# A change to a kernel

A Trainium2 kernel in Tile for eight cores. Each change is traced through the code before it is run; then its result is given, and at the end why.

## The inputs

From the reference program:

~~~python
kernel_name = 'mk_adaln_ffn_d1_seqx_r8_3f3190'
~~~

The reference program's inputs, by name, type and shape, before any split over the cores:

~~~text
x: bfloat16 [8, 256, 128]
cond_8: bfloat16 [8, 8]
L0_cond_skill_gate: bfloat16 [8, 128, 512]
L0_cond_skill_up: bfloat16 [8, 128, 512]
L0_cond_skill_down: bfloat16 [8, 512, 128]
L0_cond_shared_gate: bfloat16 [128, 512]
L0_cond_shared_up: bfloat16 [128, 512]
L0_cond_shared_down: bfloat16 [512, 128]
L0_ffn_shared_w1: bfloat16 [256, 128]
L0_ffn_shared_w2: bfloat16 [128, 256]
L0_ffn_expert_w1: bfloat16 [8, 256, 128]
L0_ffn_expert_w2: bfloat16 [8, 128, 256]
L0_ffn_router_w: bfloat16 [8, 128]
L0_ffn_ln_gamma: bfloat16 [128]
L0_ffn_ln_beta: bfloat16 [128]
~~~

## The kernel

This version passes the check below.

~~~python
from concourse import bass, mybir
from concourse.libnrt import ArmIdentity
from concourse.masks import make_identity
from concourse.kernels.custom_comms.operand import get_peer_info
BF = mybir.dt.bfloat16
F32 = mybir.dt.float32
U32 = mybir.dt.uint32
ACT = mybir.ActivationFunctionType
ALU = mybir.AluOpType
AX = mybir.AxisListType
ENG = mybir.EngineType
CORES = ("core_a", "core_b", "hbm")
def input_shard_spec():
    return {
        "x": (CORES, None, None),
        "cond_8": (CORES, None),
        "L0_ffn_expert_w1": (CORES, None, None),
        "L0_ffn_expert_w2": (CORES, None, None),
        "L0_ffn_shared_w1": (CORES, None),
        "L0_ffn_shared_w2": (CORES, None),
    }
def kernel(tc, ins, outs):
    nc = tc.nc
    ins = {k: v[:] for k, v in ins.items()}
    out = outs[0][:]
    PE, V, S, G, SP = nc.tensor, nc.vector, nc.scalar, nc.gpsimd, nc.sync
    skill = [ins["L0_cond_skill_" + n] for n in ("gate", "up", "down")]
    shared = [ins["L0_cond_shared_" + n] for n in ("gate", "up", "down")]
    arms = {}
    for k in range(128):
        a = ArmIdentity(k, n=128)
        arms[a.logical] = a
    with (
        tc.sbuf_pool(name="c", bufs=1) as cp,
        tc.sbuf_pool(name="w", bufs=4) as wp,
        tc.psum_pool(name="ps", bufs=2) as ps,
        tc.psum_pool(name="pa", bufs=1) as pa,
    ):
        wall = cp.tile([128, 8, 512], BF, name="wall")
        wall2 = cp.tile([128, 8, 64], BF, name="wall2")
        wloc = cp.tile([128, 512], BF, name="wloc")
        wloc2 = cp.tile([128, 64], BF, name="wloc2")
        osb = [cp.tile([128, 128], BF, name=f"osb{t}") for t in range(2)]
        gath = [cp.tile([32, 8, 4, 128], BF, name=f"gath{t}") for t in range(2)]
        own = cp.tile([32, 4, 128], BF, name="own")
        lg = cp.tile([128, 8], BF, name="lg")
        x_sb = cp.tile([128, 256], BF, name="x_sb")
        raw = cp.tile([128, 768], BF, name="raw")
        mw = [[cp.tile([128, 512], BF, name=f"m{m}{n}") for n in "gud"] for m in range(3)]
        rw = cp.tile([128, 128], BF, name="rw")
        gam = cp.tile([128, 128], BF, name="gam")
        bet = cp.tile([128, 128], BF, name="bet")
        one = cp.tile([128, 128], BF, name="one")
        sm = cp.tile([128, 4], F32, name="sm")
        ident = cp.tile([128, 128], BF, name="ident")
        ident2 = cp.tile([128, 128], BF, name="ident2")
        iota = cp.tile([128, 8], U32, name="iota")
        mhalf = cp.tile([128, 1], F32, name="mhalf")
        warm = cp.tile([128, 1], F32, name="warm")
        qa = cp.tile([128, 768], BF, name="qa")
        qb = cp.tile([128, 768], BF, name="qb")
        wz = cp.tile([128, 512], BF, name="wz")
        cn = cp.tile([128, 4], F32, name="cn")
        sel = cp.tile([128, 3, 2, 128], BF, name="sel")
        with tc.manual_schedule(engines={ENG.PE, ENG.DVE, ENG.Activation, ENG.Pool, ENG.SP}):
            make_identity(nc, ident[:])
            G.iota(iota[:], [[1, 8]], base=0, channel_multiplier=0)
            G.memset(mhalf[:], -0.5)
            G.dma_start(out=raw[0:32, 512:640], in_=ins["L0_ffn_shared_w1"])
            G.dma_start(out=raw[32:48, 512:768], in_=ins["L0_ffn_shared_w2"])
            SP.dma_start(out=lg[:], in_=ins["cond_8"].broadcast_to([128, 8]))
            SP.dma_start(out=x_sb[:], in_=ins["x"][0].rearrange("(p t) d -> p (t d)", t=2))
            SP.dma_start(out=raw[:, 0:256], in_=ins["L0_ffn_expert_w1"][0].rearrange("(p j) d -> p (j d)", j=2))
            SP.dma_start(out=mw[2][0][:], in_=shared[0])
            SP.dma_start(out=raw[:, 256:512], in_=ins["L0_ffn_expert_w2"][0])
            SP.dma_start(out=mw[2][1][:], in_=shared[1])
            V.memset(warm[:], 0.0)
            V.memset(wz[:].bitcast(U32), 0)
            V.memset(raw[0:32, 640:768], 0.0)
            V.memset(cn[:, 0:1], 0.5 / 256)
            V.memset(cn[:, 1:2], -0.5 / 256)
            V.memset(cn[0:32, 0:1], 0.5 / 128)
            V.memset(cn[0:32, 1:2], -0.5 / 128)
            V.memset(sm[:], 0.0)
            V.memset(one[:], 1.0)
            V.memset(sel[:].bitcast(U32), 0)
            V.memset(bet[:].bitcast(U32), 0)
            V.memset(rw[:].bitcast(U32), 0)
            V.memset(qa[:, 512:768].bitcast(U32), 0)
            V.memset(qb[:, 512:768].bitcast(U32), 0)
            cctx = tc.collective(
                replica_groups=[list(range(8))], shared_outs=[wall[:], wall2[:], gath[0][:], gath[1][:]], sems=4
            )
            with cctx as cc:
                s_w, s_w2, s_o = cc.sems[0], cc.sems[1], cc.sems[2:]
                S.activation(warm[:], warm[:], ACT.Gelu_apprx_tanh)
                mx = cp.tile([128, 8], BF, name="mx")
                ix = cp.tile([128, 8], U32, name="ix")
                df = cp.tile([128, 1], F32, name="df")
                th = cp.tile([128, 1], F32, name="th")
                wt = cp.tile([128, 2], F32, name="wt")
                V.max(out=mx[:], in_=lg[:])
                V.max_index(out=ix[:], in_max=mx[:], in_values=lg[:])
                V.tensor_tensor(out=df[:], in0=mx[:, 0:1], in1=mx[:, 1:2], op=ALU.subtract)
                def skill_src(n, v):
                    src = skill[n][bass.ds(v, 1)]
                    return (
                        src.rearrange("o h i -> (o h) i") if n < 2
                        else src.rearrange("o (p c) h -> (o p) (c h)", c=4)
                    )
                for e, eng in ((0, SP), (1, G)):
                    v = eng.value_load(ix[0:1, e : e + 1], min_val=0, max_val=7)
                    for n in range(3):
                        if e == 0 and n == 2:
                            SP.dma_start(out=rw[0:8, :], in_=ins["L0_ffn_router_w"])
                            SP.dma_start(out=mw[2][2][:], in_=shared[2].rearrange("(p c) h -> p (c h)", c=4))
                        eng.dma_start(out=mw[e][n][:], in_=skill_src(n, v))
                SP.dma_start(out=gam[:], in_=ins["L0_ffn_ln_gamma"].unsqueeze(0).broadcast_to([128, 128]))
                SP.dma_start(out=bet[0:1, :], in_=ins["L0_ffn_ln_beta"].unsqueeze(0))
                wps = pa.tile([128, 512], F32, name="wps", tag="f")
                def spin(n, cols=512):
                    for _ in range(n):
                        PE.matmul(wps[:, :cols], lhsT=wz[:, 0:128], rhs=wz[:, :cols], start=True, stop=True)
                spin(5)
                xT = cp.tile([128, 256], BF, name="xT")
                ptx = pa.tile([128, 2, 128], BF, name="ptx", tag="pt")
                for t in range(2):
                    PE.transpose(ptx[:, t, :], x_sb[:, t * 128 : (t + 1) * 128], ident[:])
                hp = cp.tile([128, 4], F32, name="hp")
                hn = cp.tile([128, 4], F32, name="hn")
                junk = cp.tile([128, 256], BF, name="junk")
                def q_half(lo, hi, c):
                    V.tensor_scalar(hp[:, lo:hi], sm[:, lo:hi], c, 0.5e-5, ALU.mult, ALU.max)
                    V.tensor_scalar(hn[:, lo:hi], sm[:, lo:hi], -c, -0.5e-5, ALU.mult, ALU.min)
                def q_cmp(i, neg, W=V):
                    lo, hi = ((0, 128), (128, 256), (256, 512), (512, 768))[i]
                    P = 48 if i == 3 else 128
                    q, h, op = ((qa, hp, ALU.is_gt), (qb, hn, ALU.is_lt))[neg]
                    W.tensor_scalar(q[:P, lo:hi], raw[:P, lo:hi], h[:P, i : i + 1], h[:P, i : i + 1], op, ALU.mult)
                def q_mm(out_ap, sl, r0=0, r1=128):
                    for k, q in enumerate((qa, qb)):
                        PE.matmul(out_ap, lhsT=q[:, sl], rhs=ident2[:, r0:r1], start=(k == 0), stop=(k == 1))
                y = [pa.tile([128, 128], F32, name=f"y{t}", tag=f"y{t}") for t in range(2)]
                hids = {}
                gps, ups, gas = {}, {}, {}
                def mm_g(m, t):
                    gps[m, t] = gp = ps.tile([128, 4, 128], F32, name="gp", tag="g")
                    for c in range(4):
                        PE.matmul(
                            gp[:, c, :], lhsT=mw[m][0][:, c:512:4], rhs=xT[:, t * 128 : (t + 1) * 128], start=True, stop=True
                        )
                def mm_u(m, t):
                    ups[m, t] = up = (pa if (m, t) == (1, 1) else ps).tile(
                        [128, 4, 128], F32, name="up", tag="f" if (m, t) == (1, 1) else "u"
                    )
                    for c in range(4):
                        PE.matmul(
                            up[:, c, :], lhsT=mw[m][1][:, c:512:4], rhs=xT[:, t * 128 : (t + 1) * 128], start=True, stop=True
                        )
                def gelu(m, t):
                    gas[m, t] = ga = wp.tile([128, 512], BF, name="ga", bufs=6)
                    S.activation(ga[:], gps[m, t][:].rearrange("p a b -> p (a b)"), ACT.Gelu_apprx_tanh)
                def mul(m, t, part=None):
                    if part in (None, 0):
                        hids[m, t] = wp.tile([128, 512], BF, name="hid", bufs=6)
                    c = slice(0, 512) if part is None else slice(part * 256, part * 256 + 256)
                    hv = hids[m, t][:, c]
                    u = ups[m, t][:].rearrange("p a b -> p (a b)")[:, c]
                    if m == 2:
                        V.tensor_tensor(out=hv, in0=gas[m, t][:, c], in1=u, op=ALU.mult)
                    else:
                        V.scalar_tensor_tensor(hv, gas[m, t][:, c], wt[:, m : m + 1], u, ALU.mult, ALU.mult)
                def down(m, t, cs=(0, 1, 2, 3)):
                    for c in cs:
                        k = slice(c * 128, (c + 1) * 128)
                        PE.matmul(
                            y[t][:], lhsT=hids[m, t][:, k], rhs=mw[m][2][:, k],
                            start=(m == 2 and c == 0), stop=(m == 1 and c == 3),
                        )
                V.tensor_scalar(ident2[:], ident[:], 2.0, None, ALU.mult)
                V.tensor_reduce(
                    sm[:, 0:2], raw[:, 0:256].rearrange("p (j d) -> p j d", j=2), AX.X, ALU.add,
                    apply_absolute_value=True,
                )
                for t in range(2):
                    S.copy(
                        xT[:, t * 128 : (t + 1) * 128].rearrange("d (f e q) -> d e q f", f=2, e=2),
                        ptx[:, :, t * 64 : (t + 1) * 64].rearrange("d e (q f) -> d e q f", f=2),
                    )
                S.activation(junk[:], raw[:, 256:512], ACT.Abs, accum_out=sm[:, 2:3])
                S.activation(th[:], df[:], ACT.Tanh, scale=0.5)
                q_half(0, 2, 0.5 / 128)
                q_cmp(0, 0)
                q_cmp(0, 1)
                q_cmp(1, 0)
                q_cmp(1, 1)
                q_half(2, 3, 0.5 / 256)
                q_cmp(2, 0, G)
                mm_g(2, 0)
                gelu(2, 0)
                mm_g(2, 1)
                gelu(2, 1)
                mm_u(2, 0)
                mm_u(2, 1)
                q_cmp(2, 1)
                pq = pa.tile([128, 4, 128], F32, name="pq", tag="pt")
                for j in range(2):
                    q_mm(pq[:, j, :], slice(j * 128, (j + 1) * 128))
                S.copy(wloc[:, 0:256], pq[:, 0:2].rearrange("p a b -> p (a b)"))
                mul(2, 0)
                V.tensor_scalar(wt[:, 0:1], th[:], 0.5, 0.5, ALU.mult, ALU.add)
                V.tensor_scalar(wt[:, 1:2], th[:], -0.5, 0.5, ALU.mult, ALU.add)
                mul(2, 1)
                mm_g(0, 0)
                gelu(0, 0)
                mm_g(0, 1)
                gelu(0, 1)
                mm_u(0, 0)
                mul(0, 0)
                for j in range(2):
                    q_mm(pq[:, 2 + j, :], slice(256 + j, 512, 2))
                S.copy(wloc[:, 256:512], pq[:, 2:4].rearrange("p a b -> p (a b)"))
                inc = cc.remote_dma_broadcast_einops(wall[:], wloc[:], remote_sem=s_w, repeat="R p f -> S p R f")
                mm_g(1, 0)
                gelu(1, 0)
                mm_u(0, 1)
                mul(0, 1, 0)
                mm_g(1, 1)
                gelu(1, 1)
                rwp = pa.tile([128, 8], F32, name="rwp", tag="pt")
                PE.matmul(rwp[:], lhsT=rw[:], rhs=ident[:, 0:8], start=True, stop=True)
                mm_u(1, 0)
                mul(1, 0)
                mul(0, 1, 1)
                mm_u(1, 1)
                rwT = cp.tile([128, 8], BF, name="rwT")
                S.copy(rwT[:], rwp[:])
                S.activation(junk[:48, :], raw[:48, 512:768], ACT.Abs, accum_out=sm[:48, 3:4])
                S.activation(warm[:], warm[:], ACT.Silu)
                down(2, 0)
                down(0, 0)
                down(1, 0)
                down(2, 1)
                down(0, 1)
                st = cp.tile([128, 2, 6], F32, name="st")
                mv = cp.tile([128, 2, 2], F32, name="mv")
                ve = cp.tile([128, 2], F32, name="ve")
                rs = cp.tile([128, 2], F32, name="rs")
                cen = cp.tile([128, 2, 128], BF, name="cen")
                dg = cp.tile([128, 2, 128], BF, name="dg")
                hT = [cp.tile([128, 128], BF, name=f"hT{t}") for t in range(2)]
                gm = cp.tile([128, 2], F32, name="gm")
                oh = cp.tile([128, 2, 8], U32, name="oh")
                dgt = cp.tile([128, 2, 128], BF, name="dgt")
                def ln_stats(t):
                    V.bn_stats(st[:, t, :], y[t][:])
                    V.bn_aggr(mv[:, t, :], st[:, t, :])
                def ln_pow(t):
                    V.tensor_scalar(ve[:, t : t + 1], mv[:, t, 1:2], 1e-5, None, ALU.add)
                    G.tensor_tensor(out=rs[:, t : t + 1], in0=ve[:, t : t + 1], in1=mhalf[:], op=ALU.pow)
                def ln_cen(t):
                    V.scalar_tensor_tensor(cen[:, t, :], y[t][:], mv[:, t, 0:1], gam[:], ALU.subtract, ALU.mult)
                def ln_diag(t):
                    V.tensor_scalar(dg[:, t, :], ident[:], rs[:, t : t + 1], None, ALU.mult)
                pth = {}
                def ln_beta(t):
                    pth[t] = pa.tile([128, 128], F32, name=f"pth{t}", tag=("pt", "y1")[t])
                    PE.matmul(pth[t][:], lhsT=bet[:], rhs=one[:], start=True, stop=False)
                def ln_out(t):
                    p = pth[t]
                    PE.matmul(p[:], lhsT=cen[:, t, :], rhs=dg[:, t, :], start=False, stop=True)
                    (S.copy if t == 0 else V.tensor_copy)(hT[t][:], p[:])
                def router(t):
                    lp = pa.tile([128, 8], F32, name=f"lp{t}", tag="pt")[:]
                    m8, d8, t8, n8, e8 = (cp.tile([128, 8], F32, name=f"{n}{t}") for n in ("m8", "d8", "t8", "n8", "e8"))
                    i8 = cp.tile([128, 8], U32, name=f"i8{t}")
                    ss = cp.tile([128, 2], F32, name=f"ss{t}")
                    PE.matmul(lp, lhsT=hT[t][:], rhs=rwT[:], start=True, stop=True)
                    yield
                    V.max(out=m8[:], in_=lp)
                    yield
                    V.max_index(out=i8[:], in_max=m8[:], in_values=lp)
                    yield
                    V.tensor_tensor(out=d8[:], in0=lp, in1=m8[:, 0:1].broadcast_to([128, 8]), op=ALU.subtract)
                    S.activation(t8[:], d8[:], ACT.Tanh, scale=0.5)
                    yield
                    V.tensor_tensor(out=oh[:, t, :], in0=iota[:], in1=i8[:, 0:1].broadcast_to([128, 8]), op=ALU.is_equal)
                    yield
                    V.tensor_scalar(n8[:], t8[:], -1.0, 1.0, ALU.mult, ALU.add)
                    yield
                    V.reciprocal(n8[:], n8[:])
                    yield
                    V.scalar_tensor_tensor(e8[:], t8[:], 1.0, n8[:], ALU.add, ALU.mult, accum_out=ss[:, 0:1])
                    yield
                    V.reciprocal(gm[:, t : t + 1], ss[:, 0:1])
                    yield
                    V.tensor_scalar(dgt[:, t, :], ident[:], gm[:, t : t + 1], None, ALU.mult)
                    yield
                units = [(0, 1), (2, 3), (4, 5), (6, 7), (8,)]
                sv = {}
                zi = [0]
                def w1_of(e, j):
                    if e == 8:
                        return wsh[:, j * 128 : (j + 1) * 128]
                    return wall[:, e, j * 128 : (j + 1) * 128]
                def w2_of(e, j):
                    if e == 8:
                        return wall2[:, :, 32 + 16 * j : 48 + 16 * j]
                    return wall[:, e, 256 + j * 128 : 384 + j * 128]
                def ffn1(u, t):
                    n = zi[0]
                    zp = (pa if n % 3 == 2 else ps).tile([128, 2, 2, 128], F32, name="zp", tag=("g", "g", "y0")[n % 3])
                    for k, e in enumerate(units[u]):
                        for j in range(2):
                            PE.matmul(zp[:, k, j, :], lhsT=w1_of(e, j), rhs=hT[t][:], start=True, stop=True)
                    zi[0] += 1
                    n = len(units[u])
                    s = wp.tile([128, 2, 2, 128], BF, name="s", bufs=10)
                    for k in (0, 1) if (u, t) == (3, 1) else (slice(0, n),):
                        si, so = zp[:, k], s[:, k]
                        flat = "p b c -> p (b c)" if len(so.shape) == 3 else "p a b c -> p (a b c)"
                        S.activation(so.rearrange(flat), si.rearrange(flat), ACT.Silu)
                    sv[u, t] = s
                fin = {}
                oi = [0]
                def fin_start(t):
                    fin[t] = pa.tile([128, 128], F32, name=f"fin{t}", tag=("f", "pt")[t])
                    PE.matmul(fin[t][:], lhsT=xT[:, t * 128 : (t + 1) * 128], rhs=ident[:], start=True, stop=False)
                def ffn2(u, t):
                    s = sv[u, t]
                    n = oi[0]
                    oi[0] += 1
                    op = (pa if n % 3 == 2 else ps).tile([128, 2, 128], F32, name="op", tag=("u", "u", "y1")[n % 3])
                    for k, e in enumerate(units[u]):
                        for j in range(2):
                            PE.matmul(op[:, k, :], lhsT=s[:, k, j, :], rhs=w2_of(e, j), start=(j == 0), stop=(j == 1))
                    if (u, t) == (3, 1):
                        for k in range(2):
                            V.copy_predicated(
                                sel[:, 2, k, :], oh[:, t, 2 * u + k : 2 * u + k + 1].broadcast_to([128, 128]), op[:, k, :]
                            )
                    else:
                        V.copy_predicated(
                            sel[:, t], oh[:, t, 2 * u : 2 * u + 2].unsqueeze(2).broadcast_to([128, 2, 128]), op[:]
                        )
                def finish(t):
                    for j in range(2):
                        PE.matmul(fin[t][:], lhsT=sv[4, t][:, 0, j, :], rhs=w2_of(8, j), start=False, stop=False)
                    acc = [(t, 0), (t, 1)] + ([(2, 0), (2, 1)] if t else [])
                    for i, (q, k) in enumerate(acc):
                        PE.matmul(fin[t][:], lhsT=dgt[:, t, :], rhs=sel[:, q, k, :], start=False, stop=i == len(acc) - 1)
                    S.copy(osb[t][:], fin[t][:])
                ln_beta(0)
                wps = ps.tile([128, 512], F32, name="wps2", tag="g")
                spin(2)
                mul(1, 1, 0)
                down(1, 1, (0, 1))
                ln_stats(0)
                ln_pow(0)
                ln_cen(0)
                G.tensor_scalar(hp[:, 3:4], sm[:, 3:4], cn[:, 0:1], 0.5e-5, ALU.mult, ALU.max)
                G.tensor_scalar(hn[:, 3:4], sm[:, 3:4], cn[:, 1:2], -0.5e-5, ALU.mult, ALU.min)
                q_cmp(3, 0, G)
                ln_diag(0)
                ln_out(0)
                mul(1, 1, 1)
                down(1, 1, (2, 3))
                q_cmp(3, 1)
                cc.wait_inc(s_w, inc, acquire=[wall[:]])
                r0, r1 = router(0), router(1)
                def step(r, n=1):
                    for _ in range(n):
                        next(r)
                step(r0)
                ffn1(0, 0)
                ln_stats(1)
                ln_pow(1)
                ffn1(1, 0)
                ln_cen(1)
                step(r0)
                ln_diag(1)
                step(r0)
                ffn1(2, 0)
                pq2 = pa.tile([128, 64], F32, name="pq2", tag="f")
                q_mm(pq2[:, 0:48], slice(512, 640), 0, 48)
                q_mm(pq2[:, 48:64], slice(640, 768), 32, 48)
                S.copy(wloc2[:], pq2[:])
                inc2 = cc.remote_dma_broadcast_einops(wall2[:], wloc2[:], remote_sem=s_w2, repeat="R p f -> S p R f")
                ln_beta(1)
                ln_out(1)
                cc.wait_inc(s_w2, inc2, acquire=[wall2[:]])
                wsh = cp.tile([128, 256], BF, name="wsh")
                G.tensor_copy(wsh[:].rearrange("p (r i) -> p r i", r=8), wall2[:, :, 0:32])
                step(r0)
                step(r1)
                step(r0, 2)
                step(r1)
                step(r0)
                step(r1)
                step(r0, 2)
                step(r1, 2)
                ffn1(3, 0)
                ffn2(0, 0)
                step(r0)
                fin_start(0)
                ffn2(1, 0)
                step(r1)
                ffn1(0, 1)
                ffn2(2, 0)
                step(r1)
                ffn1(1, 1)
                ffn2(3, 0)
                step(r1)
                ffn1(4, 0)
                ffn1(2, 1)
                fin_start(1)
                ffn2(0, 1)
                step(r1)
                ffn1(3, 1)
                ffn2(1, 1)
                step(r1)
                ffn1(4, 1)
                ffn2(2, 1)
                ffn2(3, 1)
                finish(0)
                finish(1)
                for arm in tc.SwitchCoreId([ENG.Pool, ENG.SP, ENG.DVE]):
                    me = arm.logical % 8
                    root = arms[arm.logical - me]
                    peer = get_peer_info(arm.pa, root.pa)
                    mask = peer.peer_dma_mask
                    for t in range(2):
                        if me:
                            cc.remote_dma_fused([
                                bass.RemoteDMATransfer(
                                    pieces=[
                                        (
                                            [bass.Src(osb[t][b * 32 : b * 32 + 32, :])],
                                            [bass.Dst(
                                                gath[t][:, me, b, :], rid=peer.peer_routing_id, pnc=peer.peer_pid,
                                                write_sem=s_o[t].sem,
                                            )],
                                        )
                                        for b in range(4)
                                    ],
                                    dma_engine_mask=mask, alu_op=0,
                                )
                            ])
                        else:
                            dst = out.rearrange("r (t q b) d -> t q r (b d)", t=2, b=4)[t]
                            src = gath[t][:].rearrange("q r b d -> q r (b d)")
                            for b in range(4):
                                V.tensor_copy((own if t else gath[0][:, 0])[:, b, :], osb[t][b * 32 : b * 32 + 32, :])
                            if t:
                                SP.dma_start(out=dst[:, 0], in_=own[:].rearrange("q b d -> q (b d)"))
                            cc.wait_inc(s_o[t], 3 * 16 + 4 * 8, acquire=[gath[t][:]])
                            SP.dma_start(out=dst[:, t:], in_=src[:, t:])
~~~

## The check

Each version is built for the chip and then run in the instruction-level simulator with its race detector on. The run must end, and the outputs must be finite and agree with the reference within bounds. A version can fail by a data race, a semaphore race, a deadlock, NaN or inf, wrong values, a read of memory that it has not written, or a refusal by the build. The simulator fills memory that was never written with NaN and refuses most reads of bytes that still belong to an earlier tile. Tile gives a tile its slot at its first write; tiles of one tag take their slots in the order in which the code first writes them, while other ready work may be reordered; a deadlock over slots is found when the kernel is built.

## Change 1, to the kernel above

~~~diff
--- before.py
+++ after.py
@@ -187,6 +187,7 @@
                         xT[:, t * 128 : (t + 1) * 128].rearrange("d (f e q) -> d e q f", f=2, e=2),
                         ptx[:, :, t * 64 : (t + 1) * 64].rearrange("d e (q f) -> d e q f", f=2),
                     )
+                S.activation(junk[:48, :], raw[:48, 512:768], ACT.Abs, accum_out=sm[:48, 3:4])
                 S.activation(junk[:], raw[:, 256:512], ACT.Abs, accum_out=sm[:, 2:3])
                 S.activation(th[:], df[:], ACT.Tanh, scale=0.5)
                 q_half(0, 2, 0.5 / 128)
@@ -207,9 +208,8 @@
                 for j in range(2):
                     q_mm(pq[:, j, :], slice(j * 128, (j + 1) * 128))
                 S.copy(wloc[:, 0:256], pq[:, 0:2].rearrange("p a b -> p (a b)"))
+                V.tensor_scalar(wt[:, 0:1], th[:], 0.5, 0.5, ALU.mult, ALU.add)
                 mul(2, 0)
-                V.tensor_scalar(wt[:, 0:1], th[:], 0.5, 0.5, ALU.mult, ALU.add)
-                V.tensor_scalar(wt[:, 1:2], th[:], -0.5, 0.5, ALU.mult, ALU.add)
                 mul(2, 1)
                 mm_g(0, 0)
                 gelu(0, 0)
@@ -221,21 +221,25 @@
                     q_mm(pq[:, 2 + j, :], slice(256 + j, 512, 2))
                 S.copy(wloc[:, 256:512], pq[:, 2:4].rearrange("p a b -> p (a b)"))
                 inc = cc.remote_dma_broadcast_einops(wall[:], wloc[:], remote_sem=s_w, repeat="R p f -> S p R f")
+                hq = (hp, ALU.mult, 0.5e-5, ALU.max), (hn, ALU.mult, -0.5e-5, ALU.min)
+                for k, (h, op0, lim, op1) in enumerate(hq):
+                    G.tensor_scalar(h[:, 3:4], sm[:, 3:4], cn[:, k : k + 1], lim, op0, op1)
+                q_cmp(3, 0, G)
+                mm_u(0, 1)
+                V.tensor_scalar(wt[:, 1:2], th[:], -0.5, 0.5, ALU.mult, ALU.add)
+                mul(0, 1)
                 mm_g(1, 0)
                 gelu(1, 0)
-                mm_u(0, 1)
-                mul(0, 1, 0)
+                mm_u(1, 0)
+                mul(1, 0)
                 mm_g(1, 1)
                 gelu(1, 1)
                 rwp = pa.tile([128, 8], F32, name="rwp", tag="pt")
                 PE.matmul(rwp[:], lhsT=rw[:], rhs=ident[:, 0:8], start=True, stop=True)
-                mm_u(1, 0)
-                mul(1, 0)
-                mul(0, 1, 1)
                 mm_u(1, 1)
+                mul(1, 1)
                 rwT = cp.tile([128, 8], BF, name="rwT")
                 S.copy(rwT[:], rwp[:])
-                S.activation(junk[:48, :], raw[:48, 512:768], ACT.Abs, accum_out=sm[:48, 3:4])
                 S.activation(warm[:], warm[:], ACT.Silu)
                 down(2, 0)
                 down(0, 0)
@@ -351,21 +355,20 @@
                         PE.matmul(fin[t][:], lhsT=dgt[:, t, :], rhs=sel[:, q, k, :], start=False, stop=i == len(acc) - 1)
                     S.copy(osb[t][:], fin[t][:])
                 ln_beta(0)
+                down(1, 1)
                 wps = ps.tile([128, 512], F32, name="wps2", tag="g")
-                spin(2)
-                mul(1, 1, 0)
-                down(1, 1, (0, 1))
+                spin(3)
                 ln_stats(0)
                 ln_pow(0)
                 ln_cen(0)
-                G.tensor_scalar(hp[:, 3:4], sm[:, 3:4], cn[:, 0:1], 0.5e-5, ALU.mult, ALU.max)
-                G.tensor_scalar(hn[:, 3:4], sm[:, 3:4], cn[:, 1:2], -0.5e-5, ALU.mult, ALU.min)
-                q_cmp(3, 0, G)
+                V.bn_stats(st[:, 1, :], y[1][:])
                 ln_diag(0)
                 ln_out(0)
-                mul(1, 1, 1)
-                down(1, 1, (2, 3))
+                V.bn_aggr(mv[:, 1, :], st[:, 1, :])
+                ln_pow(1)
+                ln_cen(1)
                 q_cmp(3, 1)
+                ln_diag(1)
                 cc.wait_inc(s_w, inc, acquire=[wall[:]])
                 r0, r1 = router(0), router(1)
                 def step(r, n=1):
@@ -373,27 +376,21 @@
                         next(r)
                 step(r0)
                 ffn1(0, 0)
-                ln_stats(1)
-                ln_pow(1)
                 ffn1(1, 0)
-                ln_cen(1)
-                step(r0)
-                ln_diag(1)
-                step(r0)
+                ln_beta(1)
+                ln_out(1)
                 ffn1(2, 0)
                 pq2 = pa.tile([128, 64], F32, name="pq2", tag="f")
                 q_mm(pq2[:, 0:48], slice(512, 640), 0, 48)
                 q_mm(pq2[:, 48:64], slice(640, 768), 32, 48)
                 S.copy(wloc2[:], pq2[:])
                 inc2 = cc.remote_dma_broadcast_einops(wall2[:], wloc2[:], remote_sem=s_w2, repeat="R p f -> S p R f")
-                ln_beta(1)
-                ln_out(1)
                 cc.wait_inc(s_w2, inc2, acquire=[wall2[:]])
                 wsh = cp.tile([128, 256], BF, name="wsh")
                 G.tensor_copy(wsh[:].rearrange("p (r i) -> p r i", r=8), wall2[:, :, 0:32])
+                step(r0, 4)
+                step(r1)
                 step(r0)
-                step(r1)
-                step(r0, 2)
                 step(r1)
                 step(r0)
                 step(r1)
~~~

### Trace

1. The diff, hunk by hunk.
 - h1: the ScalarE `Abs` over `raw[:48, 512:768]` moves up, ahead of the expert-w2 `Abs`; it touches `junk`, `sm[:48, 3:4]`.
 - h2: `wt[:, 0:1]` is made before `mul(2, 0)`; the `wt[:, 1:2]` line leaves this place.
 - h3: Pool threshold ops for `hp/hn[:, 3:4]` become a loop after the first broadcast, followed by `q_cmp(3, 0, G)`; `mm_u(0, 1)`, `wt[:, 1:2]` and a whole `mul(0, 1)` come before `mm_g(1, 0)`; `mul(1, 1)` is whole and early (tags g, u, f, pt). The late `Abs` goes.
 - h4: `down(1, 1)` runs whole before `wps2`; `spin(3)`; the t=1 statistics, power, centring and diagonal move before `wait_inc(s_w)`.
 - h5: `ln_beta(1)`/`ln_out(1)` move before `ffn1(2, 0)` (tag y1); router steps are regrouped.

2. h1: does the early `Abs` read bytes with no writer? `raw[0:32, 512:640]` and `raw[32:48, 512:768]` come from the two Pool DMAs, and `V.memset(raw[0:32, 640:768], 0.0)` fills the remaining corner; all three are above it. `V.memset(sm[:], 0.0)` also precedes, so rows 48 to 127 of `sm[:, 3:4]` are zero and the accumulator column is not overwritten later. The second `Abs` rewrites `junk`, which nobody reads. Both write `junk` from one engine, with dependencies tracked. Closed.

3. h2 and the `wt` half of h3: is any `wt` column read before its write? `mul` reads `wt` only when m is not 2. VectorE order is now `wt[:, 0:1]`, mul(2,0), mul(2,1), mul(0,0), `wt[:, 1:2]`, mul(0,1), mul(1,0), mul(1,1). Column 0 is first read by mul(0,0), column 1 by mul(1,0). Both come after their writes; `th` comes from an earlier ScalarE instruction.

4. h3 Pool loop. Trip k=0: `h=hp`, `cn[:, 0:1]`, 0.5e-5, mult then max. Trip k=1: `h=hn`, `cn[:, 1:2]`, -0.5e-5, mult then min. These are exactly the removed statements. `cn` columns 0 and 1 are filled on 128 rows, with rows 0 to 31 overridden afterwards. Is anything in PSUM? `hp`, `sm`, `cn`, `raw`, `qa` all come from `cp`, which is SBUF, so the Trainium skill's rule that GpSimd cannot touch PSUM is kept. `q_cmp(3, 0, G)` writes `qa[:48, 512:768]` after the zero memset of `qa[:, 512:768]`, leaving rows 48 to 127 zero. The loop variable `h` does not leak into `q_cmp`, which binds its own local.

 Program order on Pool does not order its cores for cross-partition reads; here tracked dependencies order the write of `hp` before `q_cmp`.

5. PSUM slots through the FFN, tags g and u having 2 each. Tag g writes: gp(2,0), gp(2,1), gp(0,0), gp(0,1), gp(1,0), gp(1,1), wps2. Each third tile waits on a gelu two earlier: gp(1,0) on gelu(0,0), gp(1,1) on gelu(0,1), wps2 on gelu(1,0). All are earlier in ScalarE's stream.

 Tag u: up(2,0), up(2,1), up(0,0), up(0,1), up(1,0). up(0,1) waits on mul(2,1); up(1,0) on mul(0,0). Does VectorE stand behind something needing these PE instructions? Mul(2,1) and mul(0,0) precede mul(0,1) on VectorE, and mul(0,0) needs only up(0,0) and gelu(0,0), both issued before. No cycle.

 Tag f: `wps` has no reader beyond its own matmuls, so up(1,1) can take the slot; mul(1,1) then frees it for `pq2`.

6. `hid` and `ga`, bufs=6: six (m, t) pairs each, so there is no reuse. With `part=None`, `mul` enters `if part in (None, 0)`, makes the tile once and writes columns 0 to 511. `down` reads all four 128-column blocks written. Closed.

7. Accumulation in `y[1]`: start at down(2,1) c=0, stop at down(1,1) c=3. Between them PE runs `ln_beta(0)`, a start in tag pt. Could its start clear y1's written bits? The Trainium skill's page on PSUM confines that clear to the output's own bank, and tags pt and y1 are separate one-buffer tiles, hence separate banks. `wps2` comes after the stop, in a g bank.

 Tag pt order: ptx, pq, rwp, pth0, then lp0, lp1, fin1. pth0 waits for `S.copy(rwT[:], rwp[:])`, issued after gelu(1,1), which PE has already fed.

8. h4 VectorE stream: stats 0, ve 0, cen 0, bn_stats 1, diag 0, bn_aggr 1, ve 1, cen 1, q_cmp(3,1), diag 1. `bn_stats(st[:, 1, :], y[1][:])` needs down(1,1), which needs mul(1,1), earlier on VectorE. diag 0 waits for Pool's `rs[:, 0:1]`, whose Pool predecessors are the broadcast, thresholds and `q_cmp(3,0)`; none waits on later VectorE work. `q_cmp(3, 1)` reads `hn[:, 3:4]`, written on Pool long before. diag 1 waits for Pool's power 1, fed by ve 1. No cycle.

 `bn_stats` and `bn_aggr` split apart keep their order, so `ln_stats(1)` has its full replacement.

9. h5: pth1 takes tag y1 after `y[1]`. Its last reader is `ln_cen(1)`, now before. Next y1 users are `op` tiles with n%3==2, after `V.tensor_copy(hT[1])`. `ffn1` zp tags: n=0 g, n=1 g, n=2 y0; y0's last reader is cen 0. PE reaches `ln_beta(1)` after ffn1(1,0), which needs `wall`, `hT[0]` and g slots gp(1,1)/wps2, none held by later VectorE work. So the VectorE copy of `hT[1]`, now in front of router max steps, cannot close a cycle. pth1's start and its accumulating matmul are adjacent in PE order.

10. Router counts; the generator yields 10 times. r0: 1, then 4 (5), 1 (6), 1 (7), 2 (9), and 1 after ffn2(0,0) (10). r1: 1, 1 (2), 1 (3), 2 (5), then five singles (10). No eleventh `next`, so no StopIteration.

 Is lp1 written while lp0 is live? lp0's last read is the subtract of step 4, and `step(r0, 4)` brings r0 to step 5 before `step(r1)` writes lp1. fin1 comes after r1 step 4. `oh[:, 0]` is set at step 5, before ffn2(0,0); `oh[:, 1]` by r1's fifth step, before ffn2(0,1). `dgt` 0 and 1 are complete at step 10, before `finish`. `hT[1]` is written before lp1's matmul.

11. Broadcast 2: `pq2` reads `qa`, `qb` columns 512 to 767; q_cmp(3,0) and q_cmp(3,1) precede it. `wloc2` is written once. Waits on `s_w` then `s_w2` stay in that order on every core, with unchanged counts. The engine on which `wait_inc` sits is not printed, but every producer of broadcast 2 is issued before `wait_inc(s_w2)`, and nothing broadcast 1 needs follows `wait_inc(s_w)`.

12. Weighing: every moved read has its writer ahead, tag sequences admit no slot cycle, and the arithmetic is unchanged. The riskiest new access is pth1's early claim on y1, closed by `ln_cen(1)` standing before `wait_inc(s_w)`; next is lp1, closed by `step(r0, 4)`. The forecast is a pass.

Verdict before the run: it passes the check (chance of passing: 90 in 100).

### Result

The version passed the check.

## Why change 1 passed

A near version read memory that it had not written, or went out of bounds:

~~~text
concourse.bass_interp.WorkerFailure: Worker process crashed during simulation: 1 (exit code 1), 2 (exit code 1), 4 (exit code 1), 5 (exit code 1), 6 (exit code 1), 7 (exit code 1), 8 (exit code 1)
Worker 1 raised RuntimeError: Attempt to read data for sbuf tensor dgt_380 (id: 74) accessed memory that's uninitialized
(The other workers' errors are in this exception's `raised`, and on stderr.)
~~~

From that version to this one:

~~~diff
--- before.py
+++ after.py
@@ -389,5 +389,5 @@
                 wsh = cp.tile([128, 256], BF, name="wsh")
                 G.tensor_copy(wsh[:].rearrange("p (r i) -> p r i", r=8), wall2[:, :, 0:32])
-                step(r0, 3)
+                step(r0, 4)
                 step(r1)
                 step(r0)
~~~

One place that can break, as the near version did, is the count of router steps. `router(t)` yields ten times, and only the tenth stretch writes `dgt[:, t, :]`, which `finish(t)` reads as `lhsT=dgt[:, t, :]`.

The change deletes two `step(r0)` lines, those after `ln_cen(1)` and `ln_diag(1)`, and regroups the rest. In this version r0 gets 1, then 4 (5), 1 (6), 1 (7), 2 (9), and 1 after `ffn2(0, 0)` (10). r1 gets 1, 1, 1, 2 and five singles, also 10. Both slices of `dgt` are therefore written before `finish`, and no eleventh `next` is made.

The near version has `step(r0, 3)`, so r0 ends at 9 and `dgt[:, 0, :]` is never written. The message names `dgt_380` as uninitialized; the reader is likely the matmul over `sel` in `finish(0)`, since the message prints no instruction. `step(r0, 4)` prevents this. The count comes from the code, the refusal from the message.

The other moves hold. `pth1` takes tag y1 after `ln_cen(1)`, the last reader of `y[1]`. `wt[:, 1:2]` is written before `mul(1, 0)`. `lp1` takes the pt slot after r0's fourth stretch, the last to read `lp0`.

On a chip. No chip run of this version is shown, and a pass in the simulator leaves that open.

The trace in hindsight. The forecast was right. Step 10 decided it: its counts for r0 (1, 5, 6, 7, 9, 10) and r1 (1, 2, 3, 5, then five singles to 10) recount correctly, and it names `dgt` as complete before `finish`. Step 12 ranked `pth1` and `lp1` as the riskiest accesses, whereas the near run broke on `dgt`; the `lp1` reuse would also hold at four r0 steps.

Step 11 is false in "The engine on which `wait_inc` sits is not printed": by default `cc.wait_inc` executes nothing and holds no engine; later accesses to the acquired `wall` or `wall2` wait. Its conclusion is unaffected.

Step 5 is loose in "no reader beyond its own matmuls": those matmuls write `wps`, and nothing reads it. It is false in "needs only up(0,0) and gelu(0,0)": mul(0,0) also reads `wt[:, 0:1]`, which VectorE writes earlier, so no cycle follows.

To carry over. When calls that advance a step-by-step generator are removed or regrouped, total the advances for each generator against its yields, and check that the stretch writing each later-read buffer is reached before the read.
